# Pacing of the embedding gathers on the GpSimd queue: the waits between blocks and between halves of a block

A Trainium2 kernel in raw Bass, reviewed for correctness before it was run.

## The reference

~~~python
import numpy as np
import jax
import jax.numpy as jnp
def _softmax(x, axis=-1):
    return jax.nn.softmax(x, axis=axis)
def _gelu(x):
    return jax.nn.gelu(x, approximate=True)
def _silu(x):
    return jax.nn.silu(x)
def _sigmoid(x):
    return jax.nn.sigmoid(x)
def _layernorm(x, axis=-1, eps=1e-05):
    m = jnp.mean(x, axis=axis, keepdims=True)
    v = jnp.var(x, axis=axis, keepdims=True)
    return (x - m) / jnp.sqrt(v + eps)
def _scatter_add(tgt, idx, src, axis=0):
    return tgt.at[idx].add(src)
def _segment_sum(src, seg, n):
    return jax.ops.segment_sum(src, seg, n)
kernel_name = 'mk_dlrm_tower_d1_rec_r8_503080'
def setup_inputs(seed: int=0):
    np.random.seed(seed)
    _w = jnp.asarray
    def _rec_inputs():
        import jax
        import jax.numpy as jnp
        _tk = jax.random.key(seed)
        dense_ctx = jax.random.normal(jax.random.fold_in(_tk, 190), (512, 16), jnp.float32)
        ids = jnp.stack([jax.random.randint(jax.random.fold_in(_tk, 200 + f), (512,), 0, v, jnp.int32) for f, v in enumerate([1000, 12500, 12500, 1000, 12500, 12500, 125000, 12500, 12500, 12500, 1000, 12500, 1250, 1000, 1250, 1250, 12500, 12500, 125000, 1000, 12500, 1250, 1000, 1000, 1250, 12500, 12500, 12500, 1000, 1000, 1250, 1000, 1250, 1000, 1000, 1000, 12500, 1250, 12500, 1000])], axis=1)
        tbl_0 = 0.05 * jax.random.normal(jax.random.fold_in(_tk, 500 + 0), (1000, 64), jnp.float32)
        tbl_1 = 0.05 * jax.random.normal(jax.random.fold_in(_tk, 500 + 1), (12500, 64), jnp.float32)
        tbl_2 = 0.05 * jax.random.normal(jax.random.fold_in(_tk, 500 + 2), (12500, 64), jnp.float32)
        tbl_3 = 0.05 * jax.random.normal(jax.random.fold_in(_tk, 500 + 3), (1000, 64), jnp.float32)
        tbl_4 = 0.05 * jax.random.normal(jax.random.fold_in(_tk, 500 + 4), (12500, 64), jnp.float32)
        tbl_5 = 0.05 * jax.random.normal(jax.random.fold_in(_tk, 500 + 5), (12500, 64), jnp.float32)
        tbl_6 = 0.05 * jax.random.normal(jax.random.fold_in(_tk, 500 + 6), (125000, 64), jnp.float32)
        tbl_7 = 0.05 * jax.random.normal(jax.random.fold_in(_tk, 500 + 7), (12500, 64), jnp.float32)
        tbl_8 = 0.05 * jax.random.normal(jax.random.fold_in(_tk, 500 + 8), (12500, 64), jnp.float32)
        tbl_9 = 0.05 * jax.random.normal(jax.random.fold_in(_tk, 500 + 9), (12500, 64), jnp.float32)
        tbl_10 = 0.05 * jax.random.normal(jax.random.fold_in(_tk, 500 + 10), (1000, 64), jnp.float32)
        tbl_11 = 0.05 * jax.random.normal(jax.random.fold_in(_tk, 500 + 11), (12500, 64), jnp.float32)
        tbl_12 = 0.05 * jax.random.normal(jax.random.fold_in(_tk, 500 + 12), (1250, 64), jnp.float32)
        tbl_13 = 0.05 * jax.random.normal(jax.random.fold_in(_tk, 500 + 13), (1000, 64), jnp.float32)
        tbl_14 = 0.05 * jax.random.normal(jax.random.fold_in(_tk, 500 + 14), (1250, 64), jnp.float32)
        tbl_15 = 0.05 * jax.random.normal(jax.random.fold_in(_tk, 500 + 15), (1250, 64), jnp.float32)
        tbl_16 = 0.05 * jax.random.normal(jax.random.fold_in(_tk, 500 + 16), (12500, 64), jnp.float32)
        tbl_17 = 0.05 * jax.random.normal(jax.random.fold_in(_tk, 500 + 17), (12500, 64), jnp.float32)
        tbl_18 = 0.05 * jax.random.normal(jax.random.fold_in(_tk, 500 + 18), (125000, 64), jnp.float32)
        tbl_19 = 0.05 * jax.random.normal(jax.random.fold_in(_tk, 500 + 19), (1000, 64), jnp.float32)
        tbl_20 = 0.05 * jax.random.normal(jax.random.fold_in(_tk, 500 + 20), (12500, 64), jnp.float32)
        tbl_21 = 0.05 * jax.random.normal(jax.random.fold_in(_tk, 500 + 21), (1250, 64), jnp.float32)
        tbl_22 = 0.05 * jax.random.normal(jax.random.fold_in(_tk, 500 + 22), (1000, 64), jnp.float32)
        tbl_23 = 0.05 * jax.random.normal(jax.random.fold_in(_tk, 500 + 23), (1000, 64), jnp.float32)
        tbl_24 = 0.05 * jax.random.normal(jax.random.fold_in(_tk, 500 + 24), (1250, 64), jnp.float32)
        tbl_25 = 0.05 * jax.random.normal(jax.random.fold_in(_tk, 500 + 25), (12500, 64), jnp.float32)
        tbl_26 = 0.05 * jax.random.normal(jax.random.fold_in(_tk, 500 + 26), (12500, 64), jnp.float32)
        tbl_27 = 0.05 * jax.random.normal(jax.random.fold_in(_tk, 500 + 27), (12500, 64), jnp.float32)
        tbl_28 = 0.05 * jax.random.normal(jax.random.fold_in(_tk, 500 + 28), (1000, 64), jnp.float32)
        tbl_29 = 0.05 * jax.random.normal(jax.random.fold_in(_tk, 500 + 29), (1000, 64), jnp.float32)
        tbl_30 = 0.05 * jax.random.normal(jax.random.fold_in(_tk, 500 + 30), (1250, 64), jnp.float32)
        tbl_31 = 0.05 * jax.random.normal(jax.random.fold_in(_tk, 500 + 31), (1000, 64), jnp.float32)
        tbl_32 = 0.05 * jax.random.normal(jax.random.fold_in(_tk, 500 + 32), (1250, 64), jnp.float32)
        tbl_33 = 0.05 * jax.random.normal(jax.random.fold_in(_tk, 500 + 33), (1000, 64), jnp.float32)
        tbl_34 = 0.05 * jax.random.normal(jax.random.fold_in(_tk, 500 + 34), (1000, 64), jnp.float32)
        tbl_35 = 0.05 * jax.random.normal(jax.random.fold_in(_tk, 500 + 35), (1000, 64), jnp.float32)
        tbl_36 = 0.05 * jax.random.normal(jax.random.fold_in(_tk, 500 + 36), (12500, 64), jnp.float32)
        tbl_37 = 0.05 * jax.random.normal(jax.random.fold_in(_tk, 500 + 37), (1250, 64), jnp.float32)
        tbl_38 = 0.05 * jax.random.normal(jax.random.fold_in(_tk, 500 + 38), (12500, 64), jnp.float32)
        tbl_39 = 0.05 * jax.random.normal(jax.random.fold_in(_tk, 500 + 39), (1000, 64), jnp.float32)
        _rk = jax.random.fold_in(_tk, 7)
        W_top1 = 0.0354441 * jax.random.normal(jax.random.fold_in(_tk, 801), (796, 512), jnp.float32)
        W_top2 = 0.0441942 * jax.random.normal(jax.random.fold_in(_tk, 802), (512, 256), jnp.float32)
        W_top3 = 0.0625 * jax.random.normal(jax.random.fold_in(_tk, 803), (256, 1), jnp.float32)
        b_top1 = jnp.zeros((512,), jnp.float32)
        b_top2 = jnp.zeros((256,), jnp.float32)
        return (dense_ctx, ids, tbl_0, tbl_1, tbl_2, tbl_3, tbl_4, tbl_5, tbl_6, tbl_7, tbl_8, tbl_9, tbl_10, tbl_11, tbl_12, tbl_13, tbl_14, tbl_15, tbl_16, tbl_17, tbl_18, tbl_19, tbl_20, tbl_21, tbl_22, tbl_23, tbl_24, tbl_25, tbl_26, tbl_27, tbl_28, tbl_29, tbl_30, tbl_31, tbl_32, tbl_33, tbl_34, tbl_35, tbl_36, tbl_37, tbl_38, tbl_39, W_top1, b_top1, W_top2, b_top2, W_top3)
    dense_ctx, ids, tbl_0, tbl_1, tbl_2, tbl_3, tbl_4, tbl_5, tbl_6, tbl_7, tbl_8, tbl_9, tbl_10, tbl_11, tbl_12, tbl_13, tbl_14, tbl_15, tbl_16, tbl_17, tbl_18, tbl_19, tbl_20, tbl_21, tbl_22, tbl_23, tbl_24, tbl_25, tbl_26, tbl_27, tbl_28, tbl_29, tbl_30, tbl_31, tbl_32, tbl_33, tbl_34, tbl_35, tbl_36, tbl_37, tbl_38, tbl_39, W_top1, b_top1, W_top2, b_top2, W_top3 = _rec_inputs()
    def _L0_rec_setup():
        import jax, jax.numpy as jnp
        import numpy as np
        def _pair_indices(num_fields):
            i_idx, j_idx = np.triu_indices(num_fields, k=1)
            return (jnp.asarray(i_idx), jnp.asarray(j_idx))
        key = jax.random.key(seed)
        k1, k2 = jax.random.split(key)
        B, F, D = (256, 40, 64)
        P = F * (F - 1) // 2
        x = jax.random.normal(k1, (B, F, D), dtype=jnp.float32)
        W = jax.random.normal(k2, (P, D, D), dtype=jnp.float32) * (1.0 / np.sqrt(D))
        return {'x': x, 'W': W}
    _L0_rec_all = _L0_rec_setup()
    _L0_rec_in = {k: v for k, v in _L0_rec_all.items() if k in ('W',)}
    del _L0_rec_all
    return {'dense_ctx': dense_ctx, 'ids': ids, 'tbl_0': tbl_0, 'tbl_1': tbl_1, 'tbl_2': tbl_2, 'tbl_3': tbl_3, 'tbl_4': tbl_4, 'tbl_5': tbl_5, 'tbl_6': tbl_6, 'tbl_7': tbl_7, 'tbl_8': tbl_8, 'tbl_9': tbl_9, 'tbl_10': tbl_10, 'tbl_11': tbl_11, 'tbl_12': tbl_12, 'tbl_13': tbl_13, 'tbl_14': tbl_14, 'tbl_15': tbl_15, 'tbl_16': tbl_16, 'tbl_17': tbl_17, 'tbl_18': tbl_18, 'tbl_19': tbl_19, 'tbl_20': tbl_20, 'tbl_21': tbl_21, 'tbl_22': tbl_22, 'tbl_23': tbl_23, 'tbl_24': tbl_24, 'tbl_25': tbl_25, 'tbl_26': tbl_26, 'tbl_27': tbl_27, 'tbl_28': tbl_28, 'tbl_29': tbl_29, 'tbl_30': tbl_30, 'tbl_31': tbl_31, 'tbl_32': tbl_32, 'tbl_33': tbl_33, 'tbl_34': tbl_34, 'tbl_35': tbl_35, 'tbl_36': tbl_36, 'tbl_37': tbl_37, 'tbl_38': tbl_38, 'tbl_39': tbl_39, 'W_top1': W_top1, 'b_top1': b_top1, 'W_top2': W_top2, 'b_top2': b_top2, 'W_top3': W_top3, 'L0_rec_W': _L0_rec_in['W']}
def reference(dense_ctx, ids, tbl_0, tbl_1, tbl_2, tbl_3, tbl_4, tbl_5, tbl_6, tbl_7, tbl_8, tbl_9, tbl_10, tbl_11, tbl_12, tbl_13, tbl_14, tbl_15, tbl_16, tbl_17, tbl_18, tbl_19, tbl_20, tbl_21, tbl_22, tbl_23, tbl_24, tbl_25, tbl_26, tbl_27, tbl_28, tbl_29, tbl_30, tbl_31, tbl_32, tbl_33, tbl_34, tbl_35, tbl_36, tbl_37, tbl_38, tbl_39, W_top1, b_top1, W_top2, b_top2, W_top3, L0_rec_W):
    import jax
    import jax.numpy as jnp
    def _L0_rec_ref(x, W):
        import jax, jax.numpy as jnp
        import numpy as np
        def _pair_indices(num_fields):
            i_idx, j_idx = np.triu_indices(num_fields, k=1)
            return (jnp.asarray(i_idx), jnp.asarray(j_idx))
        B, F, D = x.shape
        i_idx, j_idx = _pair_indices(F)
        vi = x[:, i_idx, :]
        vj = x[:, j_idx, :]
        viW = jnp.einsum('bpd,pde->bpe', vi, W)
        out = jnp.einsum('bpe,bpe->bp', viW, vj)
        return out
    e = jnp.stack([tbl_0[ids[:, 0]], tbl_1[ids[:, 1]], tbl_2[ids[:, 2]], tbl_3[ids[:, 3]], tbl_4[ids[:, 4]], tbl_5[ids[:, 5]], tbl_6[ids[:, 6]], tbl_7[ids[:, 7]], tbl_8[ids[:, 8]], tbl_9[ids[:, 9]], tbl_10[ids[:, 10]], tbl_11[ids[:, 11]], tbl_12[ids[:, 12]], tbl_13[ids[:, 13]], tbl_14[ids[:, 14]], tbl_15[ids[:, 15]], tbl_16[ids[:, 16]], tbl_17[ids[:, 17]], tbl_18[ids[:, 18]], tbl_19[ids[:, 19]], tbl_20[ids[:, 20]], tbl_21[ids[:, 21]], tbl_22[ids[:, 22]], tbl_23[ids[:, 23]], tbl_24[ids[:, 24]], tbl_25[ids[:, 25]], tbl_26[ids[:, 26]], tbl_27[ids[:, 27]], tbl_28[ids[:, 28]], tbl_29[ids[:, 29]], tbl_30[ids[:, 30]], tbl_31[ids[:, 31]], tbl_32[ids[:, 32]], tbl_33[ids[:, 33]], tbl_34[ids[:, 34]], tbl_35[ids[:, 35]], tbl_36[ids[:, 36]], tbl_37[ids[:, 37]], tbl_38[ids[:, 38]], tbl_39[ids[:, 39]]], axis=1)
    z = _L0_rec_ref(e, L0_rec_W)
    z = z.reshape(z.shape[0], -1)
    h = jnp.concatenate([z, dense_ctx], axis=1)
    h = jnp.maximum(h @ W_top1 + b_top1, 0.0)
    h = jnp.maximum(h @ W_top2 + b_top2, 0.0)
    y = h @ W_top3
    return y
_drawn_inputs = setup_inputs
def setup_inputs(seed=0):
    import zlib
    import numpy as np
    out = dict(_drawn_inputs(seed))
    spreads = {'b_top1': (0.0, 0.1), 'b_top2': (0.0, 0.1)}
    factors = {}
    for name, (base, spread) in spreads.items():
        noise = np.random.default_rng([zlib.crc32(name.encode()), seed]).standard_normal(out[name].shape)
        drawn = base * np.exp(spread * noise) if base else spread * noise
        out[name] = jnp.asarray(drawn.astype(out[name].dtype))
    for name, factor in factors.items():
        out[name] = (out[name] * factor).astype(out[name].dtype)
    return out
~~~

## The kernel before

This version passed the check below.

~~~python
from contextlib import ExitStack
import numpy as np
import concourse.bass as bass
from concourse import mybir
F32 = mybir.dt.float32
I32 = mybir.dt.int32
ALU = mybir.AluOpType
ACT = mybir.ActivationFunctionType
P = 128
B = 512
BT = B // P
F = 40
D = 64
NB = F // 2
DENSE = 16
H1, H2 = 512, 256
M1, M2 = H1 // P, H2 // P
CELLS = [("cell", i, k) for k in range(NB) for i in range(k)]
SMALL = 1000
TC = -(-SMALL // P)
SMALL_BLOCKS = [0, 2, 4]
NSM = len(SMALL_BLOCKS)
GATHERED = [k for k in range(NB) if k not in SMALL_BLOCKS]
def slots_in_order():
    slots = []
    for k in range(NB):
        slots += [("cell", i, k) for i in range(k)]
        if k % 2:
            slots.append(("diag", k // 2, k))
    return slots
SLOTS = slots_in_order()
NS = len(SLOTS)
FIRST_SLOT = [0] + [next(n for n, s in enumerate(SLOTS) if s[2] == k) for k in range(1, NB)]
W_AT = {n: at for at, n in enumerate(n for n, s in enumerate(SLOTS) if s[0] == "cell")}
PIECE = 8
NP = -(-len(W_AT) // PIECE)
PIECE_LAST = [max(n for n, at in W_AT.items() if at // PIECE == q) for q in range(NP)]
RW = 8
CHUNKS = [(n, a) for n, s in enumerate(SLOTS) for a in range(2 if s[0] == "cell" else 1)]
NCH = len(CHUNKS)
BATCH = 4
NBATCH = -(-NCH // BATCH)
BANK_BATCHES = 16
NZ = -(-NBATCH // BANK_BATCHES)
CHUNK_SLOT = [n for n, _ in CHUNKS]
LAST_CHUNK = {n: c for c, (n, _) in enumerate(CHUNKS)}
PAIR_OF_BATCHES = 2
LAG = 3
UR, PR = 3, 8
GR = 4
OHR = 7
DENSE_ROW = (NZ - 1) * P + P - DENSE
PRODS = [0]
for _s in SLOTS:
    PRODS.append(PRODS[-1] + (1 if _s[0] == "cell" else 2))
def z_row(c, half):
    batch, group = divmod(c, BATCH)
    bank, s = divmod(batch, BANK_BATCHES)
    return bank * P + 32 * group + 2 * s + half
def batch_end(b):
    return min(BATCH * b + BATCH, NCH)
def batch_slot(b):
    return CHUNK_SLOT[batch_end(b) - 1]
def batches_after(n):
    out = []
    for b in range(0, NBATCH, PAIR_OF_BATCHES):
        last = min(b + PAIR_OF_BATCHES, NBATCH) - 1
        if min(batch_slot(last) + LAG, NS - 1) == n:
            out += range(b, last + 1)
    return out
def item_slot(k):
    if k < 2:
        return 0
    return max(FIRST_SLOT[k] - 2, FIRST_SLOT[k - 1])
def look_up_slot(k):
    return max(item_slot(k) - 1, 0)
W1_AT = 12
W_FIRST = 2
def program(nc, ids, ids_small, small, row_of, w_cell, w_diag, tables, w1, w2, w3, b1, b2, dense, ident, sel, out):
    with ExitStack() as ctx:
        def sb(name, shape, dt=F32):
            return ctx.enter_context(nc.sbuf_tensor(name, shape, dt))
        def psum(name, shape):
            return ctx.enter_context(nc.psum_tensor(name, shape, F32))
        def sem(name):
            return ctx.enter_context(nc.semaphore(name))
        ids_sb = sb("ids_sb", [P, BT, F], I32)
        gath = sb("gath", [P, GR, BT, 2, D])
        xt = sb("xt", [P, NB, B])
        row_sb = sb("row_sb", [P, TC])
        w_ring = sb("w_ring", [P, RW, PIECE * P])
        wd_sb = sb("wd_sb", [P, NB // 2, D])
        prod = sb("prod", [P, PR, 2, B])
        ident_sb = sb("ident_sb", [P, P])
        sel_sb = sb("sel_sb", [P, 62])
        w3_sb = sb("w3_sb", [P, M2])
        b1_sb = sb("b1_sb", [P, M1])
        b2_sb = sb("b2_sb", [P, M2])
        late = sb("late", [P, 2 * NZ * B + M1 * H2])
        one_hot = xt[:, NB - 2 * OHR:NB, :].rearrange("p (r h) n -> p r h n", h=2)
        z_sb = late[:, 0:NZ * B].rearrange("p (t n) -> p t n", n=B)
        w1_sb = late[:, NZ * B:2 * NZ * B].rearrange("p (t n) -> p t n", n=H1)
        w2_sb = late[:, 2 * NZ * B:].rearrange("p (t n) -> p t n", n=H2)
        small_sb = late[:, 0:2 * NSM * TC * D].rearrange("p (f c d) -> p f c d", c=TC, d=D)
        ids_bc = late[:, 2 * NSM * TC * D:2 * NSM * (TC * D + B)].bitcast(I32).rearrange("p (f n) -> p f n", n=B)
        h1_sb = prod[:, 0:2, :, :].rearrange("p a c n -> p (a c) n")
        h2_sb = prod[:, 2, :, :]
        y_sb = prod[0:1, 3, 0, :]
        u = psum("u", [P, UR, 2, B])
        xp = psum("xp", [P, B])
        zp = psum("zp", [P, B])
        h1_ps = u[:, 0:2, :, :].rearrange("p a c n -> p (a c) n")
        h2_ps, y_ps = u[:, 2, :, :], xp[0:1, :]
        ids_in = sem("ids_in")
        row_in = sem("row_in")
        small_in = [sem(f"small_in{s}") for s in range(NSM)]
        small_first_in = sem("small_first_in")
        ids_bc_in = [sem(f"ids_bc_in{s}") for s in range(NSM)]
        ident_in = sem("ident_in")
        sel_in = sem("sel_in")
        diag_in = sem("diag_in")
        w_in = [sem(f"w_in{r}") for r in range(RW)]
        tower_in = sem("tower_in")
        gathered = [sem(f"gathered{r}") for r in range(GR)]
        hot_ready = sem("hot_ready")
        hot_used = sem("hot_used")
        item_done = sem("item_done")
        x_ready = sem("x_ready")
        u_filled = sem("u_filled")
        prod_ready = sem("prod_ready")
        summed = sem("summed")
        z_ready = sem("z_ready")
        h1_mm = sem("h1_mm")
        h1_act = sem("h1_act")
        h1_dve = sem("h1_dve")
        h2_mm = sem("h2_mm")
        h2_act = sem("h2_act")
        h2_dve = sem("h2_dve")
        y_mm = sem("y_mm")
        y_ready = sem("y_ready")
        stored = sem("stored")
        block = ctx.enter_context(nc.Block())
        @block.sync
        def _(sp):
            def load_small(s):
                sp.dma_start(ids_bc[:, 2 * s:2 * s + 2, :],
                             ids_small[:, 2 * s:2 * s + 2, :]).then_inc(ids_bc_in[s], 16)
                sp.dma_start(small_sb[:, 2 * s:2 * s + 2, :, :],
                             small[:, 2 * s:2 * s + 2, :, :]).then_inc(small_in[s], 16)
            def load_w(q):
                if q >= RW:
                    sp.wait_ge(u_filled, PIECE_LAST[q - RW] + 1)
                sp.dma_start(w_ring[:, q % RW, :], w_cell[q]).then_inc(w_in[q % RW], 16)
            sp.dma_start(ids_sb[:, :, :], ids).then_inc(ids_in, 16)
            sp.dma_start(ids_bc[:, 0:2, :], ids_small[:, 0:2, :]).then_inc(ids_bc_in[0], 16)
            sp.dma_start(small_sb[:, 0:2, 0:TC // 2, :], small[:, 0:2, 0:TC // 2, :]).then_inc(small_first_in, 16)
            sp.dma_start(small_sb[:, 0:2, TC // 2:TC, :], small[:, 0:2, TC // 2:TC, :]).then_inc(small_in[0], 16)
            sp.dma_start(ident_sb[:, :], ident).then_inc(ident_in, 16)
            load_small(1)
            load_w(0)
            sp.dma_start(sel_sb[:, :], sel).then_inc(sel_in, 16)
            sp.dma_start(wd_sb[:, :, :], w_diag).then_inc(diag_in, 16)
            sp.wait_ge(gathered[0], 16 * 2 * BT)
            for s in range(2, NSM):
                load_small(s)
            for q in range(1, NP):
                load_w(q)
                if q == W1_AT:
                    sp.wait_ge(item_done, SMALL_BLOCKS[-1] + 1)
                    sp.dma_start(w1_sb, w1).then_inc(tower_in, 16)
                    sp.dma_start(w2_sb, w2).then_inc(tower_in, 16)
                    sp.dma_start(w3_sb[:, :], w3).then_inc(tower_in, 16)
                    sp.dma_start(b1_sb[:, :], b1).then_inc(tower_in, 16)
                    sp.dma_start(b2_sb[:, :], b2).then_inc(tower_in, 16)
                    sp.dma_start(z_sb[P - DENSE:P, NZ - 1, :], dense).then_inc(tower_in, 16)
            sp.wait_ge(y_ready, 1)
            sp.dma_start(out, y_sb).then_inc(stored, 16)
            sp.wait_ge(stored, 16)
        @block.gpsimd
        def _(pool):
            pool.wait_ge(ids_in, 16)
            for g, k in enumerate(GATHERED):
                if g:
                    pool.wait_ge(gathered[(g - 1) % GR], 16 * 2 * BT * ((g - 1) // GR + 1))
                if g >= GR:
                    pool.wait_ge(item_done, GATHERED[g - GR] + 1)
                for half in range(2):
                    f = 2 * k + half
                    if g and half:
                        pool.wait_ge(gathered[g % GR], 16 * BT * (2 * (g // GR) + 1))
                    for t in range(BT):
                        pool.indirect_dma_start(
                            gath[:, g % GR, t, half, :], None, tables[f],
                            bass.IndirectOffsetOnAxis(ap=ids_sb[:, t, f:f + 1], axis=0),
                        ).then_inc(gathered[g % GR], 16)
        @block.scalar
        def _(act):
            act.dma_start(row_sb[:, :], row_of).then_inc(row_in, 16)
            for k in range(NB):
                act.wait_ge(item_done, k + 1)
                act.activation(xt[:, k, :], xp[:, :], ACT.Copy).then_inc(x_ready, 1)
                for t in range(NZ):
                    last = batch_slot(min(BANK_BATCHES * (t + 1), NBATCH) - 1) + LAG + 4
                    if k < NB - 1 and FIRST_SLOT[k] <= last < FIRST_SLOT[k + 1] and t < NZ - 1:
                        act.wait_ge(summed, BANK_BATCHES * (t + 1))
                        act.activation(z_sb[:, t, :], zp[:, :], ACT.Copy).then_inc(z_ready, 1)
            taken = sum(1 for t in range(NZ - 1)
                        if batch_slot(BANK_BATCHES * (t + 1) - 1) + LAG + 4 < FIRST_SLOT[NB - 1])
            for t in range(taken, NZ - 1):
                act.wait_ge(summed, BANK_BATCHES * (t + 1))
                act.activation(z_sb[:, t, :], zp[:, :], ACT.Copy).then_inc(z_ready, 1)
            act.wait_ge(summed, NBATCH)
            act.activation(z_sb[0:P - DENSE, NZ - 1, :], zp[0:P - DENSE, :], ACT.Copy).then_inc(z_ready, 1)
            act.wait_ge(tower_in, 16 * 6)
            for m in range(0, M1, 2):
                act.wait_ge(h1_mm, m + 1)
                act.activation(h1_sb[:, m, :], h1_ps[:, m, :], ACT.Relu,
                               bias=b1_sb[:, m:m + 1]).then_inc(h1_act, 1)
            act.wait_ge(h2_mm, 1)
            act.activation(h2_sb[:, 0, :], h2_ps[:, 0, :], ACT.Relu,
                           bias=b2_sb[:, 0:1]).then_inc(h2_act, 1)
            act.wait_ge(y_mm, 1)
            act.activation(y_sb, y_ps, ACT.Copy).then_inc(y_ready, 1)
        @block.tensor
        def _(pe):
            def form_item(k):
                if k:
                    pe.wait_ge(x_ready, k)
                if k in GATHERED:
                    g = GATHERED.index(k)
                    pe.wait_ge(ident_in, 16)
                    pe.wait_ge(gathered[g % GR], 16 * 2 * BT * (g // GR + 1))
                    for t in range(BT):
                        rows = gath[:, g % GR, t, :, :].rearrange("p a d -> p (a d)")
                        mm = pe.transpose(xp[:, t * P:(t + 1) * P], rows, ident_sb[:, :])
                    mm.then_inc(item_done, 1)
                    return
                s = SMALL_BLOCKS.index(k)
                if s == 0:
                    pe.wait_ge(small_first_in, 16)
                else:
                    pe.wait_ge(small_in[s], 16)
                for c in range(TC):
                    if s == 0 and c == TC // 2:
                        pe.wait_ge(small_in[0], 16)
                    pe.wait_ge(hot_ready, TC * s + c + 1)
                    for half in range(2):
                        mm = pe.matmul(xp[half * D:half * D + D, :], small_sb[:, 2 * s + half, c, :],
                                       one_hot[:, (TC * s + c) % OHR, half, :], start=c == 0, stop=c == TC - 1)
                    if c < TC - 1:
                        mm.then_inc(hot_used, 1)
                mm.then_inc(item_done, 1)
            def fill(n):
                what, i, k = SLOTS[n]
                if n >= UR:
                    pe.wait_ge(prod_ready, PRODS[n - UR + 1])
                if what == "diag":
                    pe.wait_ge(diag_in, 16)
                    pe.wait_ge(x_ready, k + 1)
                    pe.matmul(u[D:P, n % UR, 0, :], wd_sb[0:D, i, :], xt[0:D, 2 * i, :], start=True, stop=True)
                    pe.matmul(u[0:D, n % UR, 1, :], wd_sb[D:P, i, :], xt[D:P, 2 * i + 1, :],
                              start=True, stop=True).then_inc(u_filled, 1)
                    return
                q, at = divmod(W_AT[n], PIECE)
                if at == 0:
                    pe.wait_ge(w_in[q % RW], 16 * (q // RW + 1))
                if i == k - 1:
                    pe.wait_ge(x_ready, i + 1)
                for a in range(2):
                    rows = slice(a * D, a * D + D)
                    mm = pe.matmul(u[:, n % UR, a, :], w_ring[rows, q % RW, at * P:(at + 1) * P],
                                   xt[rows, i, :], start=True, stop=True)
                mm.then_inc(u_filled, 1)
            def sum_batch(b):
                bank, s = divmod(b, BANK_BATCHES)
                if s == 0 and bank > 0:
                    pe.wait_ge(z_ready, bank)
                if b == 0:
                    pe.wait_ge(sel_in, 16)
                pe.wait_ge(prod_ready, PRODS[batch_slot(b) + 1])
                for c in range(b * BATCH, batch_end(b)):
                    n, a = CHUNKS[c]
                    g = c % BATCH
                    last = s == BANK_BATCHES - 1 or c + BATCH >= NCH
                    mm = pe.matmul(zp[32 * g:32 * g + 32, :], sel_sb[:, 30 - 2 * s:62 - 2 * s],
                                   prod[:, n % PR, a, :], start=s == 0, stop=last)
                mm.then_inc(summed, 1)
            for n in range(NS):
                for k in range(NB):
                    if item_slot(k) == n:
                        form_item(k)
                fill(n)
                for b in batches_after(n):
                    sum_batch(b)
            pe.wait_ge(tower_in, 16 * 6)
            for t in range(NZ):
                pe.wait_ge(z_ready, t + 1)
                for m in range(M1):
                    mm = pe.matmul(h1_ps[:, m, :], w1_sb[:, t, m * P:(m + 1) * P], z_sb[:, t, :],
                                   start=t == 0, stop=t == NZ - 1)
                    if t == NZ - 1:
                        mm.then_inc(h1_mm, 1)
            for t in range(M1):
                if t % 2 == 0:
                    pe.wait_ge(h1_act, t // 2 + 1)
                else:
                    pe.wait_ge(h1_dve, t // 2 + 1)
                for m in range(M2):
                    mm = pe.matmul(h2_ps[:, m, :], w2_sb[:, t, m * P:(m + 1) * P], h1_sb[:, t, :],
                                   start=t == 0, stop=t == M1 - 1)
                    if t == M1 - 1:
                        mm.then_inc(h2_mm, 1)
            pe.wait_ge(h2_act, 1)
            pe.matmul(y_ps, w3_sb[:, 0:1], h2_sb[:, 0, :], start=True, stop=False)
            pe.wait_ge(h2_dve, 1)
            pe.matmul(y_ps, w3_sb[:, 1:2], h2_sb[:, 1, :], start=False, stop=True).then_inc(y_mm, 1)
        @block.vector
        def _(dve):
            def look_up(s):
                for c in range(TC):
                    h = TC * s + c
                    if h >= OHR:
                        s0, c0 = divmod(h - OHR, TC)
                        if c0 == TC - 1:
                            dve.wait_ge(item_done, SMALL_BLOCKS[s0] + 1)
                        else:
                            dve.wait_ge(hot_used, (TC - 1) * s0 + c0 + 1)
                    if c == 0:
                        dve.wait_ge(ids_bc_in[s], 16)
                    dve.tensor_scalar(one_hot[:, h % OHR, :, :], ids_bc[:, 2 * s:2 * s + 2, :], row_sb[:, c:c + 1],
                                      None, ALU.is_equal).then_inc(hot_ready, 1)
            def multiply(n):
                what, i, k = SLOTS[n]
                dve.wait_ge(u_filled, n + 1)
                if n >= PR:
                    dve.wait_ge(summed, LAST_CHUNK[n - PR] // BATCH + 1)
                if what == "diag":
                    dve.tensor_tensor(prod[D:P, n % PR, 0, :], u[D:P, n % UR, 0, :], xt[D:P, 2 * i, :],
                                      ALU.mult).then_inc(prod_ready, 1)
                    dve.tensor_tensor(prod[0:D, n % PR, 0, :], u[0:D, n % UR, 1, :], xt[0:D, 2 * i + 1, :],
                                      ALU.mult).then_inc(prod_ready, 1)
                    return
                if i == 0:
                    dve.wait_ge(x_ready, k + 1)
                x = xt[:, k, :].unsqueeze(1).broadcast_to([P, 2, B])
                dve.tensor_tensor(prod[:, n % PR, :, :], u[:, n % UR, :, :], x, ALU.mult).then_inc(prod_ready, 1)
            dve.wait_ge(row_in, 16)
            for n in range(NS):
                for s, k in enumerate(SMALL_BLOCKS):
                    if look_up_slot(k) == n:
                        look_up(s)
                multiply(n)
            dve.wait_ge(tower_in, 16 * 6)
            for m in range(1, M1, 2):
                dve.wait_ge(h1_mm, m + 1)
                dve.tensor_scalar(h1_sb[:, m, :], h1_ps[:, m, :], b1_sb[:, m:m + 1], 0.0,
                                  ALU.add, ALU.max).then_inc(h1_dve, 1)
            dve.wait_ge(h2_mm, 2)
            dve.tensor_scalar(h2_sb[:, 1, :], h2_ps[:, 1, :], b2_sb[:, 1:2], 0.0,
                              ALU.add, ALU.max).then_inc(h2_dve, 1)
def pair_number(order, i, j):
    a, b = sorted((order[i], order[j]))
    return a * F - a * (a + 1) // 2 + b - a - 1, order[i] > order[j]
def pair_weight(w, order, i, j):
    n, swapped = pair_number(order, i, j)
    return w[n].T if swapped else w[n]
def cell_weights(w, order):
    got = np.zeros((NP, P, PIECE, P), w.dtype)
    for n, at in W_AT.items():
        _, i, k = SLOTS[n]
        for a in range(2):
            for half in range(2):
                got[at // PIECE, a * D:a * D + D, at % PIECE, half * D:half * D + D] = \
                    pair_weight(w, order, 2 * i + a, 2 * k + half)
    return got.reshape(NP, P, PIECE * P)
def diag_weights(w, order):
    got = np.zeros((P, NB // 2, D), w.dtype)
    for m in range(NB // 2):
        got[:D, m] = pair_weight(w, order, 4 * m, 4 * m + 1)
        got[D:, m] = pair_weight(w, order, 4 * m + 3, 4 * m + 2)
    return got
def top_rows(w, order):
    got = np.zeros((NZ * P, w.shape[1]), w.dtype)
    for c, (n, a) in enumerate(CHUNKS):
        what, i, k = SLOTS[n]
        for half in range(2):
            if what == "cell":
                pair = 2 * i + a, 2 * k + half
            else:
                pair = (4 * i, 4 * i + 1) if half else (4 * i + 2, 4 * i + 3)
            got[z_row(c, half)] = w[pair_number(order, *pair)[0]]
    got[DENSE_ROW:DENSE_ROW + DENSE] = w[F * (F - 1) // 2:]
    return tiles(got)
def tiles(w):
    return np.ascontiguousarray(w.reshape(-1, P, w.shape[1]).transpose(1, 0, 2))
def kernel(**inputs):
    import concourse.bacc as bacc
    from concourse.bass_utils import run_bass_kernel_spmd
    x = {name: np.asarray(a) for name, a in inputs.items()}
    sel = np.zeros((P, 62), np.float32)
    sel[:D, 30] = 1
    sel[D:, 31] = 1
    small_fields = [2 * k + half for k in SMALL_BLOCKS for half in range(2)]
    sizes = [x[f"tbl_{f}"].shape[0] for f in range(F)]
    first = [f for f in range(F) if sizes[f] == SMALL][:2 * NSM]
    rest = iter([f for f in range(F) if f not in first])
    order = [first[small_fields.index(f)] if f in small_fields else next(rest) for f in range(F)]
    ids = x["ids"][:, order]
    small = np.zeros((2 * NSM, TC * P, D), np.float32)
    for n, f in enumerate(first):
        small[n, :SMALL] = x[f"tbl_{f}"]
    data = {
        "ids": np.ascontiguousarray(ids.reshape(BT, P, F).transpose(1, 0, 2)),
        "ids_small": np.ascontiguousarray(ids[:, small_fields].T),
        "small": np.ascontiguousarray(small.reshape(2 * NSM, TC, P, D).transpose(2, 0, 1, 3)),
        "row_of": np.arange(TC * P, dtype=np.float32).reshape(TC, P).T.copy(),
        "w_cell": cell_weights(x["L0_rec_W"], order),
        "w_diag": diag_weights(x["L0_rec_W"], order),
        "w_top1": top_rows(x["W_top1"], order),
        "w_top2": tiles(x["W_top2"]),
        "w_top3": np.ascontiguousarray(x["W_top3"].reshape(M2, P).T),
        "b_top1": np.ascontiguousarray(x["b_top1"].reshape(M1, P).T),
        "b_top2": np.ascontiguousarray(x["b_top2"].reshape(M2, P).T),
        "dense": np.ascontiguousarray(x["dense_ctx"].T),
        "ident": np.eye(P, dtype=np.float32),
        "sel": sel,
    }
    for f in order:
        if f not in first:
            data[f"tbl_{f}"] = x[f"tbl_{f}"]
    nc = bacc.Bacc("TRN2", target_bir_lowering=False, num_devices=1)
    arrays, aps = {}, {}
    for name, a in data.items():
        arrays[f"in_{name}"] = a
        aps[name] = nc.dram_tensor(f"in_{name}", a.shape, mybir.dt.from_np(a.dtype), kind="ExternalInput").ap()
    out = nc.dram_tensor("y", (B, 1), F32, kind="ExternalOutput").ap()
    ids_small = aps["ids_small"].unsqueeze(0).broadcast_to([P, 2 * NSM, B])
    program(nc, aps["ids"], ids_small, aps["small"], aps["row_of"],
            [aps["w_cell"][q] for q in range(NP)], aps["w_diag"], [aps.get(f"tbl_{f}") for f in order],
            aps["w_top1"], aps["w_top2"], aps["w_top3"], aps["b_top1"], aps["b_top2"], aps["dense"],
            aps["ident"], aps["sel"], out.rearrange("b o -> o b"))
    return run_bass_kernel_spmd(nc, [arrays], core_ids=[0]).results[0]["y"]
~~~

## The change

The GpSimd queue gathers embedding rows for 17 field pairs into a four-slot ring, eight indirect DMAs per pair, and paces itself so that only a few gathers are outstanding. The change lowers both pacing waits by one DMA's increment. The next group of four gathers can then be issued while the last gather of the previous group is still completing, which hides part of the fixed DMA completion latency. The consumers' own waits keep the full counts.

~~~diff
--- before.py
+++ after.py
@@ -180,15 +180,15 @@
         def _(pool):
             pool.wait_ge(ids_in, 16)
             for g, k in enumerate(GATHERED):
                 if g:
-                    pool.wait_ge(gathered[(g - 1) % GR], 16 * 2 * BT * ((g - 1) // GR + 1))
+                    pool.wait_ge(gathered[(g - 1) % GR], 16 * 2 * BT * ((g - 1) // GR + 1) - 16)
                 if g >= GR:
                     pool.wait_ge(item_done, GATHERED[g - GR] + 1)
                 for half in range(2):
                     f = 2 * k + half
                     if g and half:
-                        pool.wait_ge(gathered[g % GR], 16 * BT * (2 * (g // GR) + 1))
+                        pool.wait_ge(gathered[g % GR], 16 * BT * (2 * (g // GR) + 1) - 16)
                     for t in range(BT):
                         pool.indirect_dma_start(
                             gath[:, g % GR, t, half, :], None, tables[f],
                             bass.IndirectOffsetOnAxis(ap=ids_sb[:, t, f:f + 1], axis=0),
~~~

## The check

The check is the build for the chip, then a run in the instruction-level simulator with its race detector on. The run must end, and the outputs must be finite and agree with the reference within bounds. The ways it can end:

A. it passes
B. a data race: two accesses to the same memory (SBUF, PSUM or DRAM) that nothing orders, a PSUM bank conflict among them
C. a semaphore race: a wait that different increments can meet, or an increment or clear that is not ordered with a wait and can change what the wait sees
D. deadlock or hang: instructions wait on each other for ever, whether the build finds the cycle, the simulator stops, or the run times out
E. NaN or inf turns up in an output or on the way
F. wrong values: finite, but they differ from the reference by more than the check allows
G. a read of memory that was never written or still holds another tile's data, or an access out of bounds
H. the build refuses the kernel: no space, an operand or instruction that the hardware rules do not allow, or a check of the builder such as low-precision accumulation
I. the chip stops the program with an error

## The review, before the run

Only the gpsimd block changes, so the question is what its two waits protected and what they say now.

**Counts.** Each block g issues 2 × BT = 8 indirect DMAs on `gathered[g % GR]`, each adding 16, so 128 per round. The first changed wait asks for `16 * 2 * BT * ((g - 1) // GR + 1) - 16`. At g=1 that is 112 on `gathered[0]`, and at g=5 it is 240. The second asks for `16 * BT * (2 * (g // GR) + 1) - 16`: 48 at g=1..3 and 176 at g=4..7. All of these values are reachable, and each is weaker than before, so no new deadlock appears.

**Data in `gath`.** The writer is the gather and the reader is the PE transpose. The reader still waits for `16 * 2 * BT * (g // GR + 1)`, the full round. Slot reuse is held by `pool.wait_ge(item_done, GATHERED[g - GR] + 1)`. That fires after the transposes of block g-4, which themselves waited for all eight of its DMAs. No increment of one round can therefore leak into the next round's count, and no gather overwrites rows still being read. The relaxed waits were never the ordering for this buffer. Values, NaN and stale reads are safe.

**`gathered[0]` on SP.** `sp.wait_ge(gathered[0], 16 * 2 * BT)` still needs 128, the full first round. Block 4 issues on that semaphore only after item_done, hence after the round is complete. Safe.

**DMAs in flight.** In the worst order, one gather is left over from each of g-1, g-2 and g-3, one from the first half of g, and four are new: eight in all. Block 0 already issues eight without a wait, because the half wait is skipped for `g == 0`. Queue space is no worse than in the version that passed.

**Other resources.** `ids_sb` is written once before `ids_in`. `one_hot` overlaying `xt`, the `late` overlay, the PSUM tiles and the tower are untouched. Shapes, dtypes and numerics are the same.

**Place deserving least trust: the identity of the increments that meet the lowered waits.** At g=1 the queue waits for `gathered[0] >= 112`, while eight DMAs issued back to back with no wait between them all add to that semaphore. Any seven of the eight meet it. On a real queue even a mix of partial completions does, since each DMA's 16 is made of one increment per SDMA engine. The Trainium skill, "DMA: Bandwidth & Descriptors", says an intermediate count does not tell which bytes have landed, and that DMAs through one queue are not ordered at completion.

The half wait has the same form: 48 with four DMAs outstanding, so any three will do.

Every other DMA wait in this kernel is for the full sum of what has been issued on its semaphore. `tower_in` is awaited at 16 × 6. `w_in[r]` has one piece per round. The two parts of the first small table have separate semaphores, `small_first_in` and `small_in[0]`. Before the change the gather waits followed the same rule: 128 after eight DMAs, and 64 after the first half.

The changed waits are the first whose satisfying set of increments is not determined. No data hangs on that set, so the result would be right. A detector that checks semaphores as well as memory should still object, because it cannot decide which DMAs the wait orders before the next instruction.

The way it could pass is a detector that treats gathers on one GpSimd queue as completing in issue order, or that objects only when bytes conflict. Nothing in the code imposes that order.

Chances: A 27%, B 3%, C 66%, D 1%, E 0.5%, F 0.5%, G 0.5%, H 1%, I 0.5%.

Forecast: C

## The result

The version failed with a semaphore race.

~~~text
SemaphoreRace: Pool (I-143) waits for semaphore $121 gathered0 >= 112, which can be met by Pool (I-119) (incremented it to 16), Pool (I-122) (incremented it to 32), Pool (I-125) (incremented it to 48), Pool (I-128) (incremented it to 64), Pool (I-131) (incremented it to 80), Pool (I-134) (incremented it to 96), Pool (I-137) (incremented it to 112) and also by Pool (I-122) (incremented it to 32), Pool (I-125) (incremented it to 48), Pool (I-128) (incremented it to 64), Pool (I-131) (incremented it to 80), Pool (I-134) (incremented it to 96), Pool (I-137) (incremented it to 112), Pool (I-140) (incremented it to 128): on hardware the wait may pass after either.
~~~

## The repair

A later version passed the same check. Against the failing version:

~~~diff
--- before.py
+++ after.py
@@ -122,6 +122,7 @@
         w_in = [sem(f"w_in{r}") for r in range(RW)]
         tower_in = sem("tower_in")
         gathered = [sem(f"gathered{r}") for r in range(GR)]
+        gathered_last = [sem(f"gathered_last{r}") for r in range(GR)]
         hot_ready = sem("hot_ready")
         hot_used = sem("hot_used")
         item_done = sem("item_done")
@@ -160,7 +161,8 @@
             load_w(0)
             sp.dma_start(sel_sb[:, :], sel).then_inc(sel_in, 16)
             sp.dma_start(wd_sb[:, :, :], w_diag).then_inc(diag_in, 16)
-            sp.wait_ge(gathered[0], 16 * 2 * BT)
+            sp.wait_ge(gathered[0], 16 * 2 * (BT - 1))
+            sp.wait_ge(gathered_last[0], 16 * 2)
             for s in range(2, NSM):
                 load_small(s)
             for q in range(1, NP):
@@ -181,18 +183,18 @@
             pool.wait_ge(ids_in, 16)
             for g, k in enumerate(GATHERED):
                 if g:
-                    pool.wait_ge(gathered[(g - 1) % GR], 16 * 2 * BT * ((g - 1) // GR + 1) - 16)
+                    pool.wait_ge(gathered[(g - 1) % GR], 16 * 2 * (BT - 1) * ((g - 1) // GR + 1))
                 if g >= GR:
                     pool.wait_ge(item_done, GATHERED[g - GR] + 1)
                 for half in range(2):
                     f = 2 * k + half
                     if g and half:
-                        pool.wait_ge(gathered[g % GR], 16 * BT * (2 * (g // GR) + 1) - 16)
+                        pool.wait_ge(gathered[g % GR], 16 * (BT - 1) * (2 * (g // GR) + 1))
                     for t in range(BT):
                         pool.indirect_dma_start(
                             gath[:, g % GR, t, half, :], None, tables[f],
                             bass.IndirectOffsetOnAxis(ap=ids_sb[:, t, f:f + 1], axis=0),
-                        ).then_inc(gathered[g % GR], 16)
+                        ).then_inc((gathered if t < BT - 1 else gathered_last)[g % GR], 16)
         @block.scalar
         def _(act):
             act.dma_start(row_sb[:, :], row_of).then_inc(row_in, 16)
@@ -229,7 +231,8 @@
                 if k in GATHERED:
                     g = GATHERED.index(k)
                     pe.wait_ge(ident_in, 16)
-                    pe.wait_ge(gathered[g % GR], 16 * 2 * BT * (g // GR + 1))
+                    pe.wait_ge(gathered[g % GR], 16 * 2 * (BT - 1) * (g // GR + 1))
+                    pe.wait_ge(gathered_last[g % GR], 16 * 2 * (g // GR + 1))
                     for t in range(BT):
                         rows = gath[:, g % GR, t, :, :].rearrange("p a d -> p (a d)")
                         mm = pe.transpose(xp[:, t * P:(t + 1) * P], rows, ident_sb[:, :])
~~~

## Which parts matter

Each of these was run through the same check:

- the repair without its part at lines 163 to 163 (from `sp.wait_ge(gathered[0], 16 * 2 * BT)`) of the failing version: failed with a semaphore race ("SemaphoreRace: SP (I-63) waits for semaphore $121 gathered0 >= 128, which can be met by Pool (I-119) (incremented it to 16), Pool (I-122) (incremented it to 32), Pool (I-125) (incremented it to 48), Pool (I-131) (incremented it to 64), Pool (I-134) (incremented it to 80), Pool (I-137) (incremented it to 96), Pool (I-223) (incremented it to 112), Pool (I-226) (incremented it to 128) and also by Pool (I-119) (incremented it to 16), Pool (I-122) (incremented it to 32), Pool (I-125) (incremented it to 48), Pool (I-131) (incremented it to 64), Pool (I-134) (i")
- the repair without its part at lines 184 to 184 (from `pool.wait_ge(gathered[(g - 1) % GR], 16 * 2 * BT * ((g - 1) // GR + 1)`) of the failing version: deadlocked ("DeadlockException: Deadlock detected! / simulate(): machine quiescent with 17 timeline(s) still parked — deadlock: /   core 0 I-144: parked on SemWait { wait: SyncWait { sync_type: semaphore, id: 121, ant_name: Some("gathered0"), wait_mode: sem_ge_imm, wait_value: Some(112), wait_reg: None }, receive_overhead_ns: 8 }")
- the repair without its part at lines 190 to 190 (from `pool.wait_ge(gathered[g % GR], 16 * BT * (2 * (g // GR) + 1) - 16)`) of the failing version: deadlocked ("DeadlockException: Deadlock detected! / simulate(): machine quiescent with 17 timeline(s) still parked — deadlock: /   core 0 I-2175: parked on SemWait { wait: SyncWait { sync_type: semaphore, id: 133, ant_name: Some("u_filled"), wait_mode: sem_ge_imm, wait_value: Some(23), wait_reg: None }, receive_overhead_ns: 11 }")
- the repair without its part at lines 195 to 195 (from `).then_inc(gathered[g % GR], 16)`) of the failing version: failed with a semaphore race ("SemaphoreRace: SP (I-63) waits for semaphore $121 gathered0 >= 96, which can be met by Pool (I-120) (incremented it to 16), Pool (I-123) (incremented it to 32), Pool (I-126) (incremented it to 48), Pool (I-129) (incremented it to 64), Pool (I-132) (incremented it to 80), Pool (I-135) (incremented it to 96) and also by Pool (I-126) (incremented it to 48), Pool (I-129) (incremented it to 64), Pool (I-132) (incremented it to 80), Pool (I-135) (incremented it to 96), Pool (I-138) (incremented it to 112), Pool (I-141) (incremented it to 128): on hardware the ")
- the repair without its part at lines 232 to 232 (from `pe.wait_ge(gathered[g % GR], 16 * 2 * BT * (g // GR + 1))`) of the failing version: deadlocked ("DeadlockException: Deadlock detected! / simulate(): machine quiescent with 26 timeline(s) still parked — deadlock: /   core 0 I-2072: parked on SemWait { wait: SyncWait { sync_type: semaphore, id: 130, ant_name: Some("hot_used"), wait_mode: sem_ge_imm, wait_value: Some(8), wait_reg: None }, receive_overhead_ns: 7 }")
- only the part of the repair at lines 125 to 125 (from `hot_ready = sem("hot_ready")`) of the failing version: failed with a semaphore race, as before

## Why

**The fault.** Two waits in the gpsimd block ask for less than the sum issued on their semaphore. The one reported is `pool.wait_ge(gathered[(g - 1) % GR], 16 * 2 * BT * ((g - 1) // GR + 1) - 16)`.

Block g=0 issues eight gathers with no wait between them, because the half wait is skipped when g is 0. Each adds 16 to `gathered[0]`, 128 in all. At g=1 the queue waits for 112, so any seven of the eight can meet it. The message names two such sets: I-119 to I-137, the first seven, and I-122 to I-140, the last seven. The eight add to one semaphore with no wait between them, so a count of 112 does not say which gathers are still out.

The half wait has the same form: at g=1 to 3 it asks for 48 with four gathers in flight, so any three will do. The tool stopped at the first wait. Whether it would report the half wait alone was not run.

**The repair.** The last gather of each half now adds to `gathered_last`. The other three add to `gathered`, so a round brings 96 on one semaphore and 32 on the other.

Pool waits for 96 per round, or 48 more after the first half. Each value is now the full sum issued so far on that semaphore, so only one set can meet it. Two known gathers per block may still be completing, so the overlap stays. This cures the cause.

**The parts.** The runs show that the new counts belong together.

- Without the `then_inc` line, all eight gathers stay on `gathered[0]`. SP's 96 can be met by any six, and the tool lists the first six and the last six.
- Without the SP line, SP asks for 128 where the first round gives 96. The missing 32 come from I-223 and I-226. The next block on `gathered[0]` is g=4, whose first half puts three gathers there. Two of the three suffice, which is the likely second set; the printed message is cut off.
- Without the first Pool wait, g=1 asks for 112 of a possible 96. The next gathers on `gathered[0]`, those of g=4, stand behind that wait in Pool's own queue. Pool waits for itself.
- Without the half wait, old and new agree at 48 for g=1 to 3. At g=4 the old line asks for 176, while only 96 + 48 = 144 has been issued. The second half of g=4 stands behind that wait in Pool's own queue, so Pool parks. Block g=4 is k=7, which PE forms at slot 22 before `fill(22)`. Hence the printed waiter for `u_filled` 23, which is the vector engine's `multiply(22)`.
- Without the PE line, PE's `form_item(1)` asks for 128 on `gathered[0]` before its `item_done` increment. Pool's g=4 gathers stand behind a wait for `item_done` 2, which is that very increment. PE waits for Pool and Pool for PE. The printed wait for `hot_used` 8 is the vector engine, starved because PE never reaches item 2.
- Declaring `gathered_last` alone changes nothing; it only supplies the names.

Restoring full counts by dropping both `- 16` gives back the earlier version, which passed, without the overlap. Restoring only one of the two waits was not run.

## On a chip

The ambiguity is real on a chip: the Trainium skill, "DMA: Bandwidth & Descriptors", says DMAs are not ordered at completion and that an intermediate count does not tell which bytes have landed. Wrong data should not follow, because PE still waits for the full round before reading `gath`, and slot reuse waits for `item_done`; this rests on the code. Whether the looser pacing could overfill the GpSimd queue's descriptor space is settled by nothing shown.

## The review in hindsight

The review forecast C and named the place and the value the tool reported. The deciding step was "Any seven of the eight meet it", drawn from eight increments of 16 with no wait between them against a wait for 112. It also separated this from data safety by checking that the transposes kept the full count and that `item_done` guards the ring slots. That correctly kept it away from B and F.

One real flaw lies in the queue argument: "eight in all" and "Queue space is no worse". That count treats each gather as either complete or wholly outstanding. The review itself says later that "even a mix of partial completions does". If each of a block's eight gathers lacks two engine increments, the count is 112 with all eight unfinished. More than eight gathers can therefore be incomplete at once, and the claim about queue space was not established. It did not affect the forecast.

## What to carry to other kernels

When a wait on a DMA semaphore is lowered below the sum issued on it, count how many DMAs can be in flight there: if several subsets reach the value, the race detector objects even when no data depends on the wait. To let particular DMAs run on past a wait, give them their own semaphore, make each wait ask for the full sum issued so far on its semaphore, and check that every consumer of the data waits on both. After such a split, recompute every wait on the old semaphore, on every engine and for the later rounds: here each count left stale gave either a deadlock or another semaphore race, and the half wait's stale count failed only at g=4, the second use of the ring.
